# A change to a kernel

A Trainium2 kernel in raw Bass. Each change is traced through the code before it is run; then its result is given, and at the end why.

## The inputs

The reference program's inputs, by name, type and shape:

~~~text
x: float32 [2, 1024, 256]
fside_Bx1x1024x16_0: float32 [2, 1, 256, 16]
cond_1024: float32 [2, 256]
L0_cond_W: float32 [256, 256]
L0_cond_fc_bias: float32 [256]
L0_ffn_router_weight: float32 [256, 16]
L0_ffn_gate_up_proj: float32 [16, 256, 256]
L0_ffn_gate_up_proj_bias: float32 [16, 256]
L0_ffn_down_proj: float32 [16, 128, 256]
L0_ffn_down_proj_bias: float32 [16, 256]
~~~

## The kernel

This version passes the check below. Parts that the changes do not touch are left out, as marked.

~~~python
import math
import concourse.bass as bass
from concourse import mybir
from contextlib import ExitStack
FP32 = mybir.dt.float32
FP32R = mybir.dt.float32r
BF16 = mybir.dt.bfloat16
U32 = mybir.dt.uint32
I32 = mybir.dt.int32
ALU = mybir.AluOpType
ACT = mybir.ActivationFunctionType
AX = mybir.AxisListType
ALPHA, LIMIT = 1.702, 7.0
GLU_MAX = LIMIT / (1.0 + math.exp(-ALPHA * LIMIT))
def adaln_moe_ffn(nc, x, fside, cond, cond_w, fc_bias, router_w, gate_up, gate_up_bias, down, down_bias, out):
    P = 128
    B, S, H = x.shape
    R = fside.shape[3]
    E, _, F2 = gate_up.shape
    INTER = F2 // 2
    TOPK = 2
    T = B * S
    NT = T // P
    HC = H // P
    GT = 4
    NG = NT // GT
    GPB = NG // B
    MAX_BLOCKS = T * TOPK // P + E - 1
    PAIRS_IN_BODY = 4
    RING = 2 * PAIRS_IN_BODY
    ITERS = -(-MAX_BLOCKS // RING)
    NB = ITERS * RING
    REGION = T + P
    XROWS = E * REGION + P
    WE = 2
    WARM_START, WARM_W, WARM_GAP, WARM_BIAS, WARM_SPREAD, WARM_EXPERTS = 11, 4, 10, 16, 2, 4
    PARTS = ("hi", "lo")
    SPLIT_AT = (0, WE, 3 * WE, 5 * WE, E)
    SPLIT_AFTER = [range(SPLIT_AT[g], SPLIT_AT[g + 1], WE) for g in range(NG)]
    RW = H + 1
    SKIP = T * TOPK
# ... lines 42 to 44 left out
    xs = nc.dram_tensor("dispatched", (XROWS, RW), FP32, kind="Internal").ap()
    rs = nc.dram_tensor("pair_results", (T * TOPK, H), FP32, kind="Internal").ap()
    rs_v = rs.rearrange("(k t p) h -> p k t h", p=P, k=TOPK)
    ctx = ExitStack()
    with ctx:
        def sb(name, shape, dt=FP32):
            return ctx.enter_context(nc.sbuf_tensor(name, shape, dt))
        def sem(name):
            return ctx.enter_context(nc.semaphore(name))
        x_sb = sb("x_sb", [P, NT, H])
        fs_nat = sb("fs_nat", [P, B, HC, R])
        fcb = sb("fcb", [P, HC])
# ... lines 57 to 74 left out
        ebase = sb("ebase", [P, E])
        iota_blk = sb("iota_blk", [E1, NB])
        iota_cnt = sb("iota_cnt", [E1, NT])
        ecol = sb("ecol", [E1, 4])
        pad = sb("pad", [P, RW])
        room = sb("room", [P, 3, 2 * 2 * INTER])
# ... lines 81 to 85 left out
        cbias = sb("cbias", [P, B, HC])
        yrow = sb("yrow", [P, NT, RW])
        lg = sb("lg", [P, NT, E])
        top = sb("top", [P, NT, 8])
        topi = sb("topi", [P, NT, 8], U32)
        mask = sb("mask", [P, GT, TOPK, E])
        multi = sb("multi", [P, GT, E1], BF16)
        gsum = sb("gsum", [P, NG, E1], BF16)
        rbase = sb("rbase", [P, GT, E])
        prod = sb("prod", [P, GT, TOPK, E])
        slot = sb("slot", [P, NT, TOPK], U32)
        ldif = sb("ldif", [P, NT])
        score = sb("score", [P, TOPK, NT])
        chosen = wT[:, :, :].rearrange("p c h -> p (c h)")[:, 0:NT * TOPK * E].rearrange(
            "p (t k e) -> p t k e", t=NT, k=TOPK)
        weff_room = weff[:, :, :, :].rearrange("p b c h -> p (b c h)")
        dense = weff_room[:, 0:NT * E].rearrange("p (t e) -> p t e", t=NT)
        dense3 = weff_room[:, NT * E:4 * NT * E].rearrange("p (t n e) -> p t n e", t=NT, n=3)
        cnt = sb("cnt", [E1, 1])
        over = sb("over", [E1, NT])
        nblk = sb("nblk", [E1, 1])
        cexc = sb("cexc", [E1, 1])
        cinc = sb("cinc", [E1, 1])
        base = sb("base", [E1, 1])
        started = sb("started", [E1, NB])
        owner = sb("owner", [E1, NB])
        rowat = sb("rowat", [E1, NB])
        rowown = sb("rowown", [E1, NB])
        table = sb("table", [1, 2, NB], I32)
        yg = sb("yg", [P, RING, RW])
        idx = sb("idx", [P, RING], U32)
        ygT = {part: sb(f"ygT_{part}", [P, 2, 2, HC, P], FP32R) for part in PARTS}
        glu, up1, act = (room[:, n, :].rearrange("p (b j f) -> p b j f", b=2, j=2) for n in range(3))
        gub = sb("gub", [P, 2, 2, F2])
        actT = {part: sb(f"actT_{part}", [P, 2, 2, P], FP32R) for part in PARTS}
        res = sb("res", [P, RING, H])
        xT = yg[:, :, :].rearrange("p a b -> p (a b)")[:, 0:2 * HC * GT * P].rearrange(
            "p (b c s) -> p b c s", b=2, c=HC)
        scoreT = [ygT[part][0:3 * E].rearrange("e a b c s -> e (a b c s)") for part in PARTS]
        yT = res[:, :, :].rearrange("p a b -> p (a b)").rearrange("p (b c s) -> p b c s", b=2, c=HC)
        def second(t):
            return yg[:, t, 0:H] if t < RING else res[:, t - RING, :]
        bank = [ctx.enter_context(nc.psum_tensor(f"bank{i}", [P, 512], FP32)) for i in range(8)]
        s_ident0 = sem("s_ident0")
        s_ident = sem("s_ident")
        s_const = sem("s_const")
        s_pad = sem("s_pad")
        s_dest = sem("s_dest")
        s_side_in = sem("s_side_in")
        s_w_in = sem("s_w_in")
        s_bias_in = sem("s_bias_in")
        s_router_in = sem("s_router_in")
        s_x = [sem(f"s_x{g}") for g in range(NG)]
        s_w = [sem(f"s_w{n}") for n in range(E // WE)]
        s_whi = sem("s_whi")
        s_wlo = sem("s_wlo")
        s_bsplit = sem("s_bsplit")
        s_db3 = sem("s_db3")
        s_ups = sem("s_ups")
        s_gub2 = sem("s_gub2")
        s_sel = sem("s_sel")
        s_gu_bias_ps = sem("s_gu_bias_ps")
        s_gu_bias = sem("s_gu_bias")
        s_gub = sem("s_gub")
        s_wT_ps = sem("s_wT_ps")
        s_wT = sem("s_wT")
        s_side_ps = sem("s_side_ps")
        s_eb = sem("s_eb")
        s_prefill = sem("s_prefill")
        s_fsT_ps = sem("s_fsT_ps")
        s_fsT = sem("s_fsT")
        s_weff = sem("s_weff")
        s_cbias = sem("s_cbias")
        s_xT_ps = sem("s_xT_ps")
        s_xT = sem("s_xT")
        s_xT_act = sem("s_xT_act")
        s_cond = sem("s_cond")
        s_yT = sem("s_yT")
        s_lg_ps = sem("s_lg_ps")
        s_lg = sem("s_lg")
        s_yn_ps = sem("s_yn_ps")
        s_yn = sem("s_yn")
        s_gsum = sem("s_gsum")
        s_multi = sem("s_multi")
        s_rank = sem("s_rank")
        s_slot = sem("s_slot")
        s_v = sem("s_v")
        s_first = [[sem(f"s_first{g}_{h}") for h in range(2)] for g in range(NG)]
        s_second = sem("s_second")
        s_cnt = sem("s_cnt")
        s_nblk = sem("s_nblk")
        s_pre = sem("s_pre")
        s_own = sem("s_own")
        s_tab_ps = sem("s_tab_ps")
        s_table = sem("s_table")
        s_yg = [sem(f"s_yg{u}") for u in range(PAIRS_IN_BODY)]
        s_ygT_ps = sem("s_ygT_ps")
        s_yhi = sem("s_yhi")
        s_ylo = sem("s_ylo")
        s_gu = sem("s_gu")
        s_glu = sem("s_glu")
        s_act = sem("s_act")
        s_actT_ps = sem("s_actT_ps")
        s_ahi = sem("s_ahi")
        s_alo = sem("s_alo")
        s_dn = sem("s_dn")
        s_res = sem("s_res")
        s_stored = [sem(f"s_stored{u}") for u in range(PAIRS_IN_BODY)]
        s_idx = sem("s_idx")
        s_up1 = sem("s_up1")
        s_back = [[sem(f"s_back{k}_{g}") for g in range(NG)] for k in range(TOPK)]
        s_score = sem("s_score")
        s_ldif = sem("s_ldif")
        s_dense = sem("s_dense")
        s_scoreT_ps = sem("s_scoreT_ps")
        s_scoreT = sem("s_scoreT")
        s_db_ps = sem("s_db_ps")
        s_db = sem("s_db")
        s_part = sem("s_part")
        s_sum = sem("s_sum")
        s_out = sem("s_out")
        xT_ps = [bank[c] for c in range(HC)]
        cond_ps = [bank[2 + c] for c in range(HC)]
# ... lines 209 to 218 left out
        def need(eng, semaphore, value):
            if not isinstance(value, int) or value > 0:
                eng.wait_ge(semaphore, value)
        def table_values(engine, row, start, n, top_value):
            return nc.values_load_multi_w_load_instructions(
                table[0:1, row, bass.ds(start, n)], engines=[engine], min_val=0, max_val=top_value,
                skip_runtime_bounds_check_because="the table's rows and experts come from counts that sum to "
                                                  "the number of pairs, whatever the inputs")[1]
        halves = [[range(t, t + GT // 2) for t in (g * GT, g * GT + GT // 2)] for g in range(NG)]
        def first_choices_placed(engine, g):
            for h in range(2):
                engine.wait_ge(s_first[g][h], 16 * GT // 2)
        def xT_copies(g, c):
            return g * HC + c + (1 if g == 0 and c == 0 else 0)
        def earlier(i, u, n):
            return (i, u - n) if u >= n else (i - 1, u - n + PAIRS_IN_BODY)
        @block.sync
        def _(sp):
            sp.dma_start(fs_nat[:, :, :, :], fside.rearrange("b a (c p) r -> p (b a) c r", p=P)).then_inc(s_side_in, 16)
            sp.dma_start(w_nat[:, :, :], cond_w.rearrange("(c p) i -> p c i", p=P)).then_inc(s_w_in, 16)
            def load_x(g):
                sp.dma_start(x_sb[:, g * GT:(g + 1) * GT, :], x_v[:, g * GT:(g + 1) * GT, :]).then_inc(s_x[g], 16)
            load_x(0)
            sp.dma_start(fcb[:, :], fc_bias.rearrange("(c p) -> p c", p=P),
                         allow_slow_non_contiguous=True).then_inc(s_bias_in, 16)
            for b in range(B):
                sp.dma_start(cnd[:, b, :], cond[b, :].rearrange("(c p) -> p c", p=P),
                             allow_slow_non_contiguous=True).then_inc(s_bias_in, 16)
            load_x(1)
            sp.dma_start(rw[:, :, :], router_w.rearrange("(c p) e -> p c e", p=P)).then_inc(s_router_in, 16)
            for g in range(2, NG):
                load_x(g)
            sp.dma_start(braw[:, 0, :], gate_up_bias).then_inc(s_eb, 16)
            sp.dma_start(braw[:, 1, :], down_bias).then_inc(s_eb, 16)
            def load_weights(e):
                gu, dn = slice(e * HC * F2, (e + WE) * HC * F2), slice(e * H, (e + WE) * H)
                sp.dma_start(wgu_raw[:, gu].rearrange("p (e c f) -> p (e c) f", c=HC, f=F2),
                             gate_up[e:e + WE, :, :].rearrange("e (c p) f -> p (e c) f", p=P)
                             ).then_inc(s_w[e // WE], 16)
                sp.dma_start(wd_raw[:, dn].rearrange("p (e h) -> p e h", h=H),
                             down[e:e + WE, :, :].rearrange("e p h -> p e h")).then_inc(s_w[e // WE], 16)
            def prefill(e, n):
                sp.dma_start(xs[e * REGION:(e + n) * REGION, :].rearrange("(e r) c -> r e c", r=REGION)[0:P, :, :],
                             pad[:, :].unsqueeze(1).broadcast_to([P, n, RW])).then_inc(s_prefill, 16)
            for e in range(0, 4 * WE, WE):
                load_weights(e)
            sp.wait_ge(s_pad, 2)
            prefill(0, E // 4)
            first_choices_placed(sp, 0)
            load_weights(4 * WE)
            prefill(E // 4, E // 4)
            sp.wait_ge(s_bsplit, 2)
            for n, part in enumerate(("hi", "lo", "hi")):
                sp.dma_start(db3[n * E:(n + 1) * E, :].bitcast(FP32),
                             bsplit[part][:, 1, :].bitcast(FP32)).then_inc(s_db3, 16)
            for n, part in enumerate(PARTS):
                sp.dma_start(gub2[n * E:(n + 1) * E, :].bitcast(FP32),
                             bsplit[part][:, 0, :].bitcast(FP32)).then_inc(s_gub2, 16)
            first_choices_placed(sp, 1)
            for e in range(5 * WE, 7 * WE, WE):
                load_weights(e)
            first_choices_placed(sp, 2)
            load_weights(7 * WE)
            prefill(E // 2, E // 4)
            first_choices_placed(sp, 3)
            prefill(3 * E // 4, E // 4)
            sp.dma_start(xs[E * REGION:XROWS, :], pad[:, :]).then_inc(s_prefill, 16)
            def load_blocks(i, rows=None):
                rows = rows or table_values(mybir.EngineType.SP, 0, i * RING, RING, XROWS - P)
                for r in range(RING):
                    if r % 2 == 0:
                        need(sp, s_idx, (i - 1) * PAIRS_IN_BODY + r // 2 + 1)
                    sp.dma_start(yg[:, r, :], xs[bass.ds(rows[r], P), :]).then_inc(s_yg[r // 2], 16)
            sp.wait_ge(s_table, 1)
            rows = table_values(mybir.EngineType.SP, 0, 0, RING, XROWS - P)
            sp.wait_ge(s_prefill, 16 * 5)
            sp.wait_ge(s_second, 16 * NT)
            load_blocks(0, rows)
            with sp.Fori(1, ITERS) as i:
                load_blocks(i)
            for u in range(PAIRS_IN_BODY):
                sp.wait_ge(s_stored[u], 32 * ITERS)
            for g in range(NG):
                ts = slice(g * GT, (g + 1) * GT)
                sp.dma_start(yrow[:, ts, 0:H], rs_v[:, 0, ts, :]).then_inc(s_back[0][g], 16)
                half, h0 = (yg[:, :, 0:H], g * GT) if g < NG // 2 else (res, g * GT - RING)
                sp.dma_start(half[:, h0:h0 + GT, :], rs_v[:, 1, ts, :]).then_inc(s_back[1][g], 16)
        @block.gpsimd
        def _(pool):
            nc.gpsimd.memset(ident[:, :], 0.0).then_inc(s_ident0, 1)
            pool.wait_ge(s_ident0, 1)
            nc.gpsimd.affine_select(out=ident[:, :], in_=ident[:, :], compare_op=ALU.not_equal, fill=1.0,
                                    base=0, pattern=[[-1, P]], channel_multiplier=1).then_inc(s_ident, 1)
            nc.gpsimd.memset(pad[:, 0:H], 0.0).then_inc(s_pad, 1)
            nc.gpsimd.iota(pad[:, H:RW].bitcast(I32), pattern=[[0, 1]], base=SKIP,
                           channel_multiplier=0).then_inc(s_pad, 1)
            nc.gpsimd.memset(tri[:, :], 1.0).then_inc(s_const, 1)
            nc.gpsimd.memset(trif[:, :], 1.0).then_inc(s_const, 1)
            nc.gpsimd.memset(ones_b[:, :], 1.0).then_inc(s_const, 1)
            nc.gpsimd.memset(ones_f[:, :], 1.0).then_inc(s_const, 1)
            nc.gpsimd.memset(ecol[:, :], 0.0).then_inc(s_const, 1)
            nc.gpsimd.iota(iota_e[:, :], pattern=[[1, E]], base=0, channel_multiplier=0,
                           allow_small_or_imprecise_dtypes=True).then_inc(s_const, 1)
            nc.gpsimd.iota(ebase[:, :], pattern=[[REGION, E]], base=P, channel_multiplier=0,
                           allow_small_or_imprecise_dtypes=True).then_inc(s_const, 1)
            nc.gpsimd.iota(iota_blk[:, :], pattern=[[1, NB]], base=0, channel_multiplier=0,
                           allow_small_or_imprecise_dtypes=True).then_inc(s_const, 1)
            nc.gpsimd.iota(iota_cnt[:, :], pattern=[[P, NT]], base=0, channel_multiplier=0,
                           allow_small_or_imprecise_dtypes=True).then_inc(s_const, 1)
            pool.wait_ge(s_const, 9)
            nc.gpsimd.affine_select(out=tri[:, :], in_=tri[:, :], compare_op=ALU.is_gt, fill=0.0,
                                    base=0, pattern=[[1, P]], channel_multiplier=-1).then_inc(s_const, 1)
            nc.gpsimd.affine_select(out=trif[:, :], in_=trif[:, :], compare_op=ALU.is_gt, fill=0.0,
                                    base=0, pattern=[[1, E1]], channel_multiplier=-1).then_inc(s_const, 1)
            nc.gpsimd.iota(ecol[:, 0:1], pattern=[[0, 1]], base=0, channel_multiplier=REGION,
                           allow_small_or_imprecise_dtypes=True).then_inc(s_const, 1)
            nc.gpsimd.affine_select(out=ecol[:, 1:2], in_=ecol[:, 1:2], compare_op=ALU.is_ge, fill=float(P),
                                    base=-E, pattern=[[0, 1]], channel_multiplier=1).then_inc(s_const, 1)
            nc.gpsimd.iota(ecol[:, 2:3], pattern=[[0, 1]], base=0, channel_multiplier=1,
                           allow_small_or_imprecise_dtypes=True).then_inc(s_const, 1)
            nc.gpsimd.affine_select(out=ecol[:, 3:4], in_=ecol[:, 3:4], compare_op=ALU.is_gt, fill=float(NB),
                                    base=E, pattern=[[0, 1]], channel_multiplier=-1).then_inc(s_const, 1)
            pool.wait_ge(s_const, 15)
            nc.gpsimd.affine_select(out=ecol[:, 2:3], in_=ecol[:, 2:3], compare_op=ALU.is_gt, fill=0.0,
                                    base=E, pattern=[[0, 1]], channel_multiplier=-1).then_inc(s_const, 1)
            nc.gpsimd.iota(yrow[:, :, H].bitcast(I32), pattern=[[P, NT]], base=0,
                           channel_multiplier=1).then_inc(s_dest, 1)
            def scatter(ts, k, done):
                for t in ts:
                    nc.gpsimd.indirect_dma_start(
                        out=xs, out_offset=bass.IndirectOffsetOnAxis(ap=slot[:, t, k:k + 1], axis=0),
                        in_=yrow[:, t, :], in_offset=None).then_inc(done, 16)
            pool.wait_ge(s_dest, 1)
            for g in range(NG):
# ... lines 353 to 356 left out
                for h in range(2):
                    pool.wait_ge(s_first[g][h], 16 * GT // 2)
                    dest = yrow[:, halves[g][h].start:halves[g][h].stop, H].bitcast(I32)
                    nc.gpsimd.tensor_scalar(dest, dest, float(T), None, ALU.add).then_inc(s_dest, 1)
                    pool.wait_ge(s_dest, 2 * g + h + 2)
                    scatter(halves[g][h], 1, s_second)
# ... lines 363 to 365 left out
            def store_blocks():
                for s in range(RING):
                    if s % 2 == 0:
                        pool.reg_add(pairs_wanted, pairs_wanted, 1)
                    pool.wait_ge(s_dest, 2 * NG + 1)
                    pool.wait_ge(s_res, pairs_wanted)
                    nc.gpsimd.indirect_dma_start(
                        out=rs, out_offset=bass.IndirectOffsetOnAxis(ap=idx[:, s:s + 1], axis=0),
                        in_=res[:, s, :], in_offset=None,
                        bounds_check=last_row, oob_is_err=False).then_inc(s_stored[s // 2], 16)
            with pool.Fori(0, ITERS):
                store_blocks()
        @block.scalar
        def _(act_e):
# ... lines 380 to 389 left out
            for g in range(NG):
# ... lines 391 to 396 left out
                for h in range(2):
                    act_e.wait_ge(s_yn_ps, 2 * g + h + 1)
                    t = g * GT + 2 * h
                    nc.scalar.activation(yrow[:, t:t + 2, 0:H], yn_ps[h], ACT.Copy).then_inc(s_yn, 1)
                if g == NG - 1:
                    act_e.wait_ge(s_ldif, 1)
                    nc.scalar.activation(score[:, 0, :], ldif[:, :], ACT.Sigmoid).then_inc(s_score, 1)
                    nc.scalar.activation(score[:, 1, :], ldif[:, :], ACT.Sigmoid, scale=-1.0).then_inc(s_score, 1)
                for e in SPLIT_AFTER[g]:
                    act_e.wait_ge(s_w[e // WE], 32)
# ... lines 407 to 418 left out
            def y_hi(p, u):
                act_e.wait_ge(s_ygT_ps, p + 1)
                need(act_e, s_gu, p - 1)
                nc.scalar.activation(ygT["hi"][:, u % 2], ygT_ps[u % 2], ACT.Copy).then_inc(s_yhi, 1)
            def act_hi(p, u):
                act_e.wait_ge(s_actT_ps, p + 1)
                need(act_e, s_dn, p - 1)
                nc.scalar.activation(actT["hi"][:, u % 2], actT_ps[u % 2], ACT.Copy).then_inc(s_ahi, 1)
            def gelu_sigmoid(p, u):
                act_e.wait_ge(s_gub, p + 1)
                need(act_e, s_act, p - 1)
                nc.scalar.activation(glu[:, u % 2], gub[:, u % 2, :, 0:F2:2],
                                     ACT.Gelu_apprx_sigmoid).then_inc(s_glu, 1)
            def copy_res(i, u):
                act_e.wait_ge(s_dn, i * PAIRS_IN_BODY + u + 1)
                nc.scalar.activation(res[:, 2 * u:2 * u + 2, :], dn_ps[u % 2], ACT.Copy).then_inc(s_res, 1)
            def copy_index(i, u):
                need(act_e, s_stored[u], 32 * i)
                nc.scalar.copy(idx[:, 2 * u:2 * u + 2], yg[:, 2 * u:2 * u + 2, H].bitcast(U32)).then_inc(s_idx, 1)
            def experts(i, first=False, last=False):
                for u in range(PAIRS_IN_BODY):
                    p = i * PAIRS_IN_BODY + u
                    if not (last and u == PAIRS_IN_BODY - 1):
                        y_hi(p + 1, u + 1)
                    if not (first and u == 0):
                        copy_index(*earlier(i, u, 1))
                    if not (first and u <= 2):
                        copy_res(*earlier(i, u, 3))
                    if not (first and u == 0):
                        act_hi(p - 1, u - 1)
                    gelu_sigmoid(p, u)
# ... lines 450 to 459 left out
            for t in range(0, NT, 2):
                act_e.wait_ge(s_sum, t + 2)
                act_e.dma_start(out_v[:, t:t + 2, :], x_sb[:, t:t + 2, :]).then_inc(s_out, 16)
            act_e.wait_ge(s_out, 16 * NT // 2)
        @block.tensor
        def _(pe):
            def warm_up(n, spare):
                for _ in range(n):
                    nc.tensor.transpose(spare[:, 0:P], ident[:, :], ident[:, :])
# ... lines 469 to 482 left out
            def side_product(b):
                pe.wait_ge(s_fsT, 2)
                for ic in range(HC):
                    last = nc.tensor.matmul(bank[6 + b][:, ic * H:(ic + 1) * H], fsTs[:, b, ic * P:(ic + 1) * P],
                                            fsT[:, b, :], start=True, stop=True)
                last.then_inc(s_side_ps, 1)
            def transpose_x(g):
                pe.wait_ge(s_x[g], 16)
                for c in range(HC):
                    if g == 1 and c == 1:
                        pe.wait_ge(s_xT_act, 1)
                    elif g >= 1:
                        pe.wait_ge(s_xT, xT_copies(g - 1, c))
                    for q in range(GT):
                        last = nc.tensor.transpose(xT_ps[c][:, q * P:(q + 1) * P],
                                                   x_sb[:, g * GT + q, c * P:(c + 1) * P], ident[:, :])
                    last.then_inc(s_xT_ps, 1)
            def cond_product(g):
                pe.wait_ge(s_xT, xT_copies(g, HC - 1))
                if g == 0:
                    pe.wait_ge(s_xT_act, 1)
                for oc in range(HC):
                    if g >= 1:
                        pe.wait_ge(s_yT, (g - 1) * HC + oc + 1)
                    for ic in range(HC):
                        last = nc.tensor.matmul(cond_ps[oc][:, :], weff[:, g // GPB, ic, oc * P:(oc + 1) * P],
                                                xT[:, g % 2, ic, :], start=(ic == 0), stop=(ic == HC - 1))
                    last.then_inc(s_cond, 1)
            def logits(g):
                pe.wait_ge(s_yT, (g + 1) * HC)
                if g >= 1:
                    pe.wait_ge(s_lg, g)
                for q in range(GT):
                    for c in range(HC):
                        last = nc.tensor.matmul(lg_ps[:, q, :], yT[:, g % 2, c, q * P:(q + 1) * P], rw[:, c, :],
                                                start=(c == 0), stop=(c == HC - 1))
                last.then_inc(s_lg_ps, 1)
            def y_by_token(g):
                for h in range(2):
                    if g >= 1:
                        pe.wait_ge(s_yn, 2 * (g - 1) + h + 1)
                    for j in range(2):
                        q = 2 * h + j
                        for c in range(HC):
                            last = nc.tensor.transpose(yn_ps[h][:, j, c * P:(c + 1) * P],
                                                       yT[:, g % 2, c, q * P:(q + 1) * P], ident[:, :])
                    last.then_inc(s_yn_ps, 1)
            def ranks(g):
                pe.wait_ge(s_gsum, g + 1)
                if g >= 1:
                    pe.wait_ge(s_slot, g)
                nc.tensor.matmul(rank_ps, tri[:, :], multi[:, :, 0:E], start=True, stop=False)
                for q in range(GT - 1):
                    n = GT - 1 - q
                    last = nc.tensor.matmul(rank_ps[:, q + 1:GT, :], ones_b[:, :],
                                            multi[:, q:q + 1, 0:E].broadcast_to([P, n, E]),
                                            start=False, stop=(g == 0 and q == GT - 2))
                for j in range(g):
                    last = nc.tensor.matmul(rank_ps, ones_b[:, :], gsum[:, j:j + 1, 0:E].broadcast_to([P, GT, E]),
                                            start=False, stop=(j == g - 1))
                last.then_inc(s_rank, 1)
# ... lines 544 to 551 left out
            pe.wait_ge(s_weff, B)
            pe.wait_ge(s_const, 16)
            for g in range(NG):
                logits(g)
                y_by_token(g)
                if g < NG - 1:
                    warm_up(WARM_GAP, bank[3])
                ranks(g)
                if g + 1 < NG:
                    cond_product(g + 1)
                if g + 2 < NG:
                    transpose_x(g + 2)
            pe.wait_ge(s_slot, NG)
            for g in range(NG):
                last = nc.tensor.matmul(bank[5][0:E1, 128:129], gsum[:, g, :], ones_b[:, 0:1],
                                        start=(g == 0), stop=(g == NG - 1))
            last.then_inc(s_cnt, 1)
            pe.wait_ge(s_nblk, 1)
            nc.tensor.matmul(bank[5][0:E1, 136:137], trif[:, :], nblk[:, :], start=True, stop=True).then_inc(s_pre, 1)
            pe.wait_ge(s_dense, 1)
            for t in range(NT):
                last = nc.tensor.transpose(scoreT_ps[t // GT][:, (t % GT) * P:(t % GT + 1) * P], dense3[:, t, :, :],
                                           ident[:, :])
                if t % GT == GT - 1:
                    last.then_inc(s_scoreT_ps, 1)
            pe.wait_ge(s_own, 1)
            nc.tensor.matmul(bank[5][0:1, 144:144 + NB], ones_f[:, 0:1], rowown[:, :], start=True, stop=True)
            nc.tensor.matmul(bank[5][0:1, 208:208 + NB], ecol[:, 2:3], owner[:, :],
                             start=True, stop=True).then_inc(s_tab_ps, 1)
            warm_up(WARM_BIAS, bank[4])
            pe.wait_ge(s_db3, 48)
            pe.wait_ge(s_yn, 2 * NG)
            pe.wait_ge(s_scoreT, NG)
            def spread_biases(n):
                if n >= 2:
                    pe.wait_ge(s_gu_bias, n - 1)
                    warm_up(WARM_SPREAD, bank[4 + n % 2])
                for j in range(2):
                    e = 2 * n + j
                    last = nc.tensor.matmul(bank[4 + n % 2][:, j * F2:(j + 1) * F2],
                                            sel[:, e:e + 1].broadcast_to([2 * E, P]), gub2[:, :],
                                            start=True, stop=True)
                last.then_inc(s_gu_bias_ps, 1)
            pe.wait_ge(s_gub2, 32)
            pe.wait_ge(s_sel, 1)
            pe.wait_ge(s_table, 1)
            for k in range(NT // 2):
                for n in range(k * E // NT, (k + 1) * E // NT):
                    spread_biases(n)
                if k >= 6:
                    pe.wait_ge(s_db, k - 5)
                for t in range(2 * k, 2 * k + 2):
                    last = nc.tensor.matmul(db_ps[k][:, t % 2, :],
                                            scoreT[t // RING][:, t % RING * P:(t % RING + 1) * P], db3[:, :],
                                            start=True, stop=True)
                last.then_inc(s_db_ps, 1)
            owners = table_values(mybir.EngineType.PE, 1, 0, RING, E - 1)
            pe.wait_ge(s_wlo, E // WE)
            pe.wait_ge(s_db, NT // 2 - 2)
            TERMS = (("hi", "hi"), ("hi", "lo"), ("lo", "hi"))
            def transpose_y(i, u):
                pe.wait_ge(s_yg[u], 32 * i + 32)
                for j in range(2):
                    for c in range(HC):
                        last = nc.tensor.transpose(ygT_ps[u % 2][:, j, c, :], yg[:, 2 * u + j, c * P:(c + 1) * P],
                                                   ident[:, :])
                last.then_inc(s_ygT_ps, 1)
            def gate_up_product(i, u, owners):
                pe.wait_ge(s_ylo, i * PAIRS_IN_BODY + u + 1)
                for j in range(2):
                    e = owners[j]
                    o = gu_ps[u % 2][:, j, :]
                    for c in range(HC):
                        for n, (yp, wp) in enumerate(TERMS):
                            last = nc.tensor.matmul(o, ygT[yp][:, u % 2, j, c, :],
                                                    wgu[wp][:, bass.ds(e * (HC * F2) + c * F2, F2)],
                                                    start=(c == 0 and n == 0),
                                                    stop=(c == HC - 1 and n == len(TERMS) - 1))
                last.then_inc(s_gu, 1)
            def transpose_act(i, u):
                pe.wait_ge(s_act, i * PAIRS_IN_BODY + u + 1)
                for j in range(2):
                    last = nc.tensor.transpose(actT_ps[u % 2][:, j, :], act[:, u % 2, j, :], ident[:, :])
                last.then_inc(s_actT_ps, 1)
            def down_product(i, u, owners):
                p = i * PAIRS_IN_BODY + u
                pe.wait_ge(s_alo, p + 1)
                need(pe, s_res, p - 1)
                for j in range(2):
                    e = owners[j]
                    o = dn_ps[u % 2][:, j, :]
                    for n, (ap, wp) in enumerate(TERMS):
                        last = nc.tensor.matmul(o, actT[ap][:, u % 2, j, :], wd[wp][:, bass.ds(e * H, H)],
                                                start=(n == 0), stop=(n == len(TERMS) - 1))
                last.then_inc(s_dn, 1)
            def experts(i, owners=None, first=False, last=False):
                end = PAIRS_IN_BODY - 1
                back = 0 if first else 4
                owners = owners or table_values(mybir.EngineType.PE, 1, i * RING - back, RING + back, E - 1)
                for u in range(PAIRS_IN_BODY):
                    if u < end:
                        transpose_y(i, u + 1)
                    elif not last:
                        transpose_y(i + 1, 0)
                    at = back + 2 * u
                    gate_up_product(i, u, owners[at:at + 2])
                    if not (first and u == 0):
                        transpose_act(*earlier(i, u, 1))
                    if first and u == 2:
                        pe.wait_ge(s_db, NT // 2)
                    if not (first and u <= 1):
                        down_product(*earlier(i, u, 2), owners[at - 4:at - 2])
# ... lines 664 to 674 left out
        def _(dve):
            own_steps = [0]
            def after(ins):
                own_steps[0] += 1
                ins.then_inc(s_v, 1)
                dve.wait_ge(s_v, own_steps[0])
            dve.wait_ge(s_fsT, 1)
            nc.vector.tensor_scalar(fsTs[:, :, :], fsT[:, :, :], 1.0 / (H * R), None, ALU.mult).then_inc(s_fsT, 1)
            def add_side(b):
                dve.wait_ge(s_side_ps, b + 1)
                dve.wait_ge(s_wT, 1)
                nc.vector.tensor_tensor(weff[:, b, :, :], bank[6 + b][:, :].rearrange("p (c h) -> p c h", c=HC),
                                        wT[:, :, :], ALU.add).then_inc(s_weff, 1)
            def split_biases():
                dve.wait_ge(s_eb, 32)
                ups = braw[:, 0, 1:F2:2]
                nc.vector.tensor_scalar(ups, ups, 1.0, None, ALU.add).then_inc(s_ups, 1)
                dve.wait_ge(s_ups, 1)
                nc.vector.tensor_copy(bsplit["hi"][:, :, :], braw[:, :, :]).then_inc(s_bsplit, 1)
                dve.wait_ge(s_bsplit, 1)
                nc.vector.tensor_tensor(bsplit["lo"][:, :, :], braw[:, :, :], bsplit["hi"][:, :, :].bitcast(FP32),
                                        ALU.subtract).then_inc(s_bsplit, 1)
                nc.vector.tensor_tensor(sel[:, :], ident[0:2 * E, 0:E], ident[0:2 * E, E:2 * E],
                                        ALU.add).then_inc(s_sel, 1)
            def split_weights(experts):
                for e in experts:
                    dve.wait_ge(s_whi, 2 * (e // WE + 1))
                    gu, dn = slice(e * HC * F2, (e + WE) * HC * F2), slice(e * H, (e + WE) * H)
                    nc.vector.tensor_tensor(wgu["lo"][:, gu], wgu_raw[:, gu], wgu["hi"][:, gu].bitcast(FP32),
                                            ALU.subtract)
                    nc.vector.tensor_tensor(wd["lo"][:, dn], wd_raw[:, dn], wd["hi"][:, dn].bitcast(FP32),
                                            ALU.subtract).then_inc(s_wlo, 1)
            def copy_xT(g):
                for c in range(HC if g else 1):
                    dve.wait_ge(s_xT_ps, g * HC + c + 1)
                    if g >= 2:
                        dve.wait_ge(s_cond, (g - 1) * HC)
                    nc.vector.tensor_copy(xT[:, g % 2, c, :], xT_ps[c][:, :]).then_inc(s_xT, 1)
            def choose(g):
                ts = slice(g * GT, (g + 1) * GT)
                dve.wait_ge(s_lg_ps, g + 1)
                nc.vector.tensor_copy(lg[:, ts, :], lg_ps).then_inc(s_lg, 1)
                dve.wait_ge(s_lg, g + 1)
                for t in range(g * GT, (g + 1) * GT):
# ... lines 719 to 729 left out
                with nc.allow_low_precision("counts up to 8 are exact"):
                    nc.vector.tensor_reduce(gsum[:, g, :], multi[:, :, :].rearrange("p t e -> p e t"),
                                            axis=AX.X, op=ALU.add).then_inc(s_gsum, 1)
            def place(g):
                ts = slice(g * GT, (g + 1) * GT)
                dve.wait_ge(s_rank, g + 1)
                after(nc.vector.tensor_tensor(rbase[:, :, :], rank_ps,
                                              ebase[:, :].unsqueeze(1).broadcast_to([P, GT, E]), ALU.add))
                after(nc.vector.tensor_tensor(prod[:, :, :, :], mask[:, :, :, :],
                                              rbase[:, :, :].unsqueeze(2).broadcast_to([P, GT, TOPK, E]), ALU.mult))
                with nc.allow_low_precision("row numbers are integers below 2^24"):
                    nc.vector.tensor_reduce(slot[:, ts, :], prod[:, :, :, :], axis=AX.X, op=ALU.add).then_inc(s_slot, 1)
            add_side(0)
            copy_xT(0)
            dve.wait_ge(s_bias_in, 16 * (1 + B))
            for b in range(B):
                last = nc.vector.tensor_tensor(cbias[:, b, :], cnd[:, b, :], fcb[:, :], ALU.add)
            last.then_inc(s_cbias, 1)
            add_side(1)
# ... lines 749 to 762 left out
            dve.wait_ge(s_cnt, 1)
            after(nc.vector.tensor_copy(cnt[:, :], bank[5][0:E1, 128:129]))
            after(nc.vector.tensor_scalar(over[:, :], iota_cnt[:, :], cnt[:, 0:1], None, ALU.is_lt))
            after(nc.vector.tensor_reduce(nblk[:, :], over[:, :], axis=AX.X, op=ALU.add))
            nc.vector.tensor_tensor(nblk[:, :], nblk[:, :], ecol[:, 3:4], ALU.add).then_inc(s_nblk, 1)
            every = [P, NT, TOPK, E]
            after(nc.vector.tensor_tensor(chosen[:, :, :, :], topi[:, :, 0:TOPK].unsqueeze(3).broadcast_to(every),
                                          iota_e[:, :].unsqueeze(1).unsqueeze(1).broadcast_to(every), ALU.is_equal))
            dve.wait_ge(s_score, 2)
            after(nc.vector.tensor_tensor(chosen[:, :, :, :], chosen[:, :, :, :],
                                          score[:, :, :].rearrange("p k t -> p t k").unsqueeze(3).broadcast_to(every),
                                          ALU.mult))
            after(nc.vector.tensor_tensor(dense[:, :, :], chosen[:, :, 0, :], chosen[:, :, 1, :], ALU.add))
            nc.vector.tensor_copy(dense3[:, :, 0, :].bitcast(FP32R), dense[:, :, :])
            after(nc.vector.tensor_copy(dense3[:, :, 1, :].bitcast(FP32R), dense[:, :, :]))
            nc.vector.tensor_tensor(dense3[:, :, 2, :], dense[:, :, :], dense3[:, :, 0, :],
                                    ALU.subtract).then_inc(s_dense, 1)
            late = SPLIT_AFTER[NG - 1]
            split_weights(late[0:1])
            dve.wait_ge(s_pre, 1)
            after(nc.vector.tensor_copy(cexc[:, :], bank[5][0:E1, 136:137]))
            after(nc.vector.tensor_tensor(cinc[:, :], cexc[:, :], nblk[:, :], ALU.add))
            after(nc.vector.tensor_tensor(base[:, :], cexc[:, :], ecol[:, 1:2], ALU.mult))
            after(nc.vector.tensor_tensor(base[:, :], base[:, :], cnt[:, :], ALU.add))
            after(nc.vector.tensor_tensor(base[:, :], base[:, :], ecol[:, 0:1], ALU.add))
            after(nc.vector.tensor_scalar(started[:, :], iota_blk[:, :], cexc[:, 0:1], None, ALU.is_ge))
            after(nc.vector.scalar_tensor_tensor(owner[:, :], iota_blk[:, :], cinc[:, 0:1], started[:, :],
                                                 ALU.is_lt, ALU.mult))
            after(nc.vector.tensor_scalar(rowat[:, :], iota_blk[:, :], ecol[:, 1:2], base[:, 0:1],
                                          ALU.mult, ALU.subtract))
            nc.vector.scalar_tensor_tensor(rowown[:, :], rowat[:, :], -1.0, owner[:, :],
                                           ALU.mult, ALU.mult).then_inc(s_own, 1)
            split_weights(late[1:2])
            dve.wait_ge(s_tab_ps, 1)
            after(nc.vector.tensor_copy(table[0:1, 0, :], bank[5][0:1, 144:144 + NB]))
            nc.vector.tensor_copy(table[0:1, 1, :], bank[5][0:1, 208:208 + NB]).then_inc(s_table, 1)
            split_weights(late[2:])
            for k in range(NT // 2):
                dve.wait_ge(s_db_ps, k + 1)
                xk = x_sb[:, 2 * k:2 * k + 2, :]
                nc.vector.tensor_tensor(xk, xk, db_ps[k], ALU.add).then_inc(s_db, 1)
            def y_lo(p, u):
                dve.wait_ge(s_yhi, p + 1)
                nc.vector.tensor_tensor(ygT["lo"][:, u % 2], ygT_ps[u % 2], ygT["hi"][:, u % 2].bitcast(FP32),
                                        ALU.subtract).then_inc(s_ylo, 1)
            def act_lo(p, u):
                dve.wait_ge(s_ahi, p + 1)
                nc.vector.tensor_tensor(actT["lo"][:, u % 2], actT_ps[u % 2], actT["hi"][:, u % 2].bitcast(FP32),
                                        ALU.subtract).then_inc(s_alo, 1)
            def add_bias(p, u, owners):
                dve.wait_ge(s_gu, p + 1)
                for j in range(2):
                    last = nc.vector.tensor_tensor(gub[:, u % 2, j, :], gu_ps[u % 2][:, j, :],
                                                   gu_bias[:, bass.ds(owners[j] * F2, F2)], ALU.add)
                last.then_inc(s_gub, 1)
            def activate(p, u):
                b = u % 2
                dve.wait_ge(s_gub, p + 1)
                nc.vector.tensor_scalar(up1[:, b], gub[:, b, :, 1:F2:2], 1.0 - LIMIT, 1.0 + LIMIT,
                                        ALU.max, ALU.min).then_inc(s_up1, 1)
                dve.wait_ge(s_up1, p + 1)
                dve.wait_ge(s_glu, p + 1)
                need(dve, s_actT_ps, p - 1)
                nc.vector.scalar_tensor_tensor(act[:, b], glu[:, b], GLU_MAX, up1[:, b],
                                               ALU.min, ALU.mult).then_inc(s_act, 1)
            def experts(i, first=False, last=False):
                owners = table_values(mybir.EngineType.DVE, 1, i * RING, RING, E - 1)
                for u in range(PAIRS_IN_BODY):
                    p = i * PAIRS_IN_BODY + u
                    if not (last and u == PAIRS_IN_BODY - 1):
                        y_lo(p + 1, u + 1)
                    add_bias(p, u, owners[2 * u:2 * u + 2])
                    if not (first and u == 0):
                        act_lo(p - 1, u - 1)
                    activate(p, u)
            y_lo(0, 0)
            dve.wait_ge(s_gu_bias, E // 2)
            experts(0, first=True)
            with dve.Fori(1, ITERS - 1) as i:
                experts(i)
            experts(ITERS - 1, last=True)
            act_lo(ITERS * PAIRS_IN_BODY - 1, PAIRS_IN_BODY - 1)
            for g in range(NG):
                for k in range(TOPK):
                    dve.wait_ge(s_back[k][g], 16)
                    for t in range(g * GT, (g + 1) * GT):
                        r = second(t) if k else yrow[:, t, 0:H]
                        last = nc.vector.scalar_tensor_tensor(x_sb[:, t, :], r, score[:, k, t:t + 1],
                                                              x_sb[:, t, :], ALU.mult, ALU.add)
                        if k == TOPK - 1:
                            last.then_inc(s_sum, 1)
                    if k == 0:
                        last.then_inc(s_part, 1)
                        dve.wait_ge(s_part, g + 1)
_INS = ["x", "fside_Bx1x1024x16_0", "cond_1024", "L0_cond_W", "L0_cond_fc_bias", "L0_ffn_router_weight",
        "L0_ffn_gate_up_proj", "L0_ffn_gate_up_proj_bias", "L0_ffn_down_proj", "L0_ffn_down_proj_bias"]
def kernel(**inputs):
    import numpy as np
    import concourse.bacc as bacc
    from concourse.bass_utils import run_bass_kernel_spmd
    nc = bacc.Bacc("TRN2", target_bir_lowering=False, num_devices=1)
    arrays, args = {}, []
    for name in _INS:
        a = np.ascontiguousarray(inputs[name])
        arrays[f"in_{name}"] = a
        args.append(nc.dram_tensor(f"in_{name}", a.shape, mybir.dt.from_np(a.dtype), kind="ExternalInput").ap())
    shape = inputs["x"].shape
    out = nc.dram_tensor("out", shape, FP32, kind="ExternalOutput").ap()
    adaln_moe_ffn(nc, *args, out)
    r = run_bass_kernel_spmd(nc, [arrays], core_ids=[0])
    return r.results[0]["out"]
~~~

## The check

Each version is built for the chip and then run in the instruction-level simulator with its race detector on. The run must end, and the outputs must be finite and agree with the reference within bounds. A version can fail by a data race, a semaphore race, a deadlock, NaN or inf, wrong values, a read of memory that it has not written, or a refusal by the build. The simulator fills memory that was never written with NaN and refuses most reads of bytes that still belong to an earlier tile.

## Change 1, to the kernel above

~~~diff
--- before.py
+++ after.py
@@ -112,6 +112,8 @@
         rowat = sb("rowat", [E1, NB])
         rowown = sb("rowown", [E1, NB])
         table = sb("table", [1, 2, NB], I32)
+        filled = sb("filled", [1, PAIRS_IN_BODY])
+        landed = sb("landed", [1, PAIRS_IN_BODY], I32)
         yg = sb("yg", [P, RING, RW])
         idx = sb("idx", [P, RING], U32)
         ygT = {part: sb(f"ygT_{part}", [P, 2, 2, HC, P], FP32R) for part in PARTS}
@@ -123,8 +125,6 @@
             "p (b c s) -> p b c s", b=2, c=HC)
         scoreT = [ygT[part][0:3 * E].rearrange("e a b c s -> e (a b c s)") for part in PARTS]
         yT = res[:, :, :].rearrange("p a b -> p (a b)").rearrange("p (b c s) -> p b c s", b=2, c=HC)
-        def second(t):
-            return yg[:, t, 0:H] if t < RING else res[:, t - RING, :]
         bank = [ctx.enter_context(nc.psum_tensor(f"bank{i}", [P, 512], FP32)) for i in range(8)]
         s_ident0 = sem("s_ident0")
         s_ident = sem("s_ident")
@@ -178,6 +178,7 @@
         s_own = sem("s_own")
         s_tab_ps = sem("s_tab_ps")
         s_table = sem("s_table")
+        s_landed = sem("s_landed")
         s_yg = [sem(f"s_yg{u}") for u in range(PAIRS_IN_BODY)]
         s_ygT_ps = sem("s_ygT_ps")
         s_yhi = sem("s_yhi")
@@ -296,13 +297,19 @@
             load_blocks(0, rows)
             with sp.Fori(1, ITERS) as i:
                 load_blocks(i)
+            sp.wait_ge(s_landed, 1)
+            wanted = [sp.value_load(landed[0:1, u:u + 1], min_val=32, max_val=32 * ITERS)
+                      for u in range(PAIRS_IN_BODY)]
+            for u in range(PAIRS_IN_BODY):
+                sp.wait_ge(s_stored[u], wanted[u])
+            for k in range(TOPK):
+                for g in range(NG):
+                    if k == 1:
+                        sp.wait_ge(s_part, g + 1)
+                    ts = slice(g * GT, (g + 1) * GT)
+                    sp.dma_start(yrow[:, ts, 0:H], rs_v[:, k, ts, :]).then_inc(s_back[k][g], 16)
             for u in range(PAIRS_IN_BODY):
                 sp.wait_ge(s_stored[u], 32 * ITERS)
-            for g in range(NG):
-                ts = slice(g * GT, (g + 1) * GT)
-                sp.dma_start(yrow[:, ts, 0:H], rs_v[:, 0, ts, :]).then_inc(s_back[0][g], 16)
-                half, h0 = (yg[:, :, 0:H], g * GT) if g < NG // 2 else (res, g * GT - RING)
-                sp.dma_start(half[:, h0:h0 + GT, :], rs_v[:, 1, ts, :]).then_inc(s_back[1][g], 16)
         @block.gpsimd
         def _(pool):
             nc.gpsimd.memset(ident[:, :], 0.0).then_inc(s_ident0, 1)
@@ -576,7 +583,8 @@
                     last.then_inc(s_scoreT_ps, 1)
             pe.wait_ge(s_own, 1)
             nc.tensor.matmul(bank[5][0:1, 144:144 + NB], ones_f[:, 0:1], rowown[:, :], start=True, stop=True)
-            nc.tensor.matmul(bank[5][0:1, 208:208 + NB], ecol[:, 2:3], owner[:, :],
+            nc.tensor.matmul(bank[5][0:1, 208:208 + NB], ecol[:, 2:3], owner[:, :], start=True, stop=True)
+            nc.tensor.matmul(bank[5][0:1, 272:272 + NB], ecol[:, 1:2], owner[:, :],
                              start=True, stop=True).then_inc(s_tab_ps, 1)
             warm_up(WARM_BIAS, bank[4])
             pe.wait_ge(s_db3, 48)
@@ -794,8 +802,12 @@
                                            ALU.mult, ALU.mult).then_inc(s_own, 1)
             split_weights(late[1:2])
             dve.wait_ge(s_tab_ps, 1)
+            nc.vector.tensor_reduce(
+                filled[:, :], bank[5][0:1, 272:272 + NB].rearrange("p (i u s) -> p u i s", i=ITERS, s=2)[:, :, :, 0],
+                axis=AX.X, op=ALU.add)
             after(nc.vector.tensor_copy(table[0:1, 0, :], bank[5][0:1, 144:144 + NB]))
             nc.vector.tensor_copy(table[0:1, 1, :], bank[5][0:1, 208:208 + NB]).then_inc(s_table, 1)
+            nc.vector.tensor_scalar(landed[:, :], filled[:, :], 32.0 / P, None, ALU.mult).then_inc(s_landed, 1)
             split_weights(late[2:])
             for k in range(NT // 2):
                 dve.wait_ge(s_db_ps, k + 1)
@@ -842,18 +854,18 @@
                 experts(i)
             experts(ITERS - 1, last=True)
             act_lo(ITERS * PAIRS_IN_BODY - 1, PAIRS_IN_BODY - 1)
-            for g in range(NG):
-                for k in range(TOPK):
+            for k in range(TOPK):
+                for g in range(NG):
                     dve.wait_ge(s_back[k][g], 16)
+                    if k == 1:
+                        dve.wait_ge(s_part, g + 1)
                     for t in range(g * GT, (g + 1) * GT):
-                        r = second(t) if k else yrow[:, t, 0:H]
-                        last = nc.vector.scalar_tensor_tensor(x_sb[:, t, :], r, score[:, k, t:t + 1],
+                        last = nc.vector.scalar_tensor_tensor(x_sb[:, t, :], yrow[:, t, 0:H], score[:, k, t:t + 1],
                                                               x_sb[:, t, :], ALU.mult, ALU.add)
-                        if k == TOPK - 1:
+                        if k == 1:
                             last.then_inc(s_sum, 1)
                     if k == 0:
                         last.then_inc(s_part, 1)
-                        dve.wait_ge(s_part, g + 1)
 _INS = ["x", "fside_Bx1x1024x16_0", "cond_1024", "L0_cond_W", "L0_cond_fc_bias", "L0_ffn_router_weight",
         "L0_ffn_gate_up_proj", "L0_ffn_gate_up_proj_bias", "L0_ffn_down_proj", "L0_ffn_down_proj_bias"]
 def kernel(**inputs):
~~~

### Trace

1. The hunks in order.
   - New SBUF tensors `filled` [1,4] FP32 and `landed` [1,4] I32.
   - `second(t)` goes.
   - New semaphore `s_landed`.
   - SP tail: waits on `s_stored[u]` for loaded values, brings both choices back into `yrow` (k=1 behind `s_part`), then makes the full waits on `s_stored`.
   - PE: a third matmul into bank 5, columns 272 onward; `s_tab_ps` moves to it.
   - DVE: a reduce into `filled` and a scale into `landed`.
   - DVE tail: k outside g, both choices read from `yrow`.

2. Sizes. With T=2048 and E=16 (`SPLIT_AT` ends 10, E and `load_weights(7 * WE)` is the last): NT=16, NG=4, MAX_BLOCKS=32+15=47, RING=8, ITERS=6, NB=48. The columns are 144..191, 208..255 and 272..319, disjoint and inside 512 fp32. SBUF grows by 32 bytes per partition before padding; part of the allocation list is left out, so no total can be formed.

3. What does the new matmul compute? `ecol[:, 1:2]` starts at 0, and `affine_select` with `is_ge`, base -E, multiplier 1 keeps 0 at row 16 and fills 128.0 in rows 0..15. `ecol[:, 3:4]` adds 48 to row 16 of `nblk`, so row 16 owns every block after the real ones. The product is therefore 128 for a real block and 0 for a filler. PE waited for `s_const` at 16, and `owner` is complete before `s_own` is raised. Operand shapes match the neighbouring matmul with `ecol[:, 2:3]`.

4. Does its `start=True` damage columns 144 or 208? The Trainium skill's PSUM page says it clears written-bits over the bank and quadrants, not data. All three are one-matmul groups, so nothing later accumulates there. Matmuls complete in program order, so the single `s_tab_ps` increment on the last covers all three.

5. Is bank 5 reused while `filled` is still being read? `spread_biases(1)` writes bank 5 after `pe.wait_ge(s_table, 1)`. On DVE the order is the reduce, the row-0 copy under `after`, then the row-1 copy that raises `s_table`. DVE is a strict FIFO, and `after` waits for the copy behind the reduce, so the reduce has finished before row 1 starts. `landed` reads only SBUF. Closed.

6. Does `landed` read a stale `filled`? A same-engine read needs more than program order. Between writer and reader stand the row-0 copy, its wait on `s_v`, and the row-1 copy. Waiting for an op behind the reduce on that FIFO covers the reduce. Closed by `after(nc.vector.tensor_copy(table[0:1, 0, :], ...))`.

7. Reduce shape: [1,48] as (i=6,u=4,s=2) becomes [1,4,6,2], and index 0 of the last gives [1,4,6]; X sums over i, giving [1,4]. It has one PSUM input and FP32 output. Block 8i+2u is the even block of pair u, matching `rows[r]` from `i * RING`. The scale 32/128=0.25 turns 128c into 32c, exact in I32.

8. Real blocks number 32 to 47 and are contiguous from 0. With 32: c=4 for each u, so 128. With 37 (0..36): evens 32, 34 and 36 give c=5,5,5,4 for u=0..3. Block 36 is real and 37 filler, so the pair is counted. With 47: block 46 is even, so c=6 for u=3, value 192. All lie in `min_val=32, max_val=192`. A pair whose odd block is real always has a real even block. No real block escapes.

9. Could `wait_ge(s_stored[u], 32c)` be met by increments of a later round? Two stores per round share the semaphore, 16 each, but the wait is at a round boundary. For i=1, u=0: Pool's store waits `s_res` at 5, which needs `copy_res(1,0)`. ACT issued `copy_index(1,0)` before it, waiting for `s_stored[0]` at 32. For i=4 that wait asks 128, and for i=5 160. Since `copy_index(i,u)` comes two slots before `copy_res(i,u)`, round i's increments begin only after all 32i have arrived. The value 32c means rounds 0..c-1 have landed. Closed by `need(act_e, s_stored[u], 32 * i)`.

10. SP can now read `rs` while the filler stores of later rounds are in flight. Do those stores touch `rs`? Filler rows start at E*REGION, because row 16 has `ecol[:,1]`=0 and base 16*REGION+`cnt`. How `multi` column 16 is filled is in left-out lines, but the passing table uses the same `rowat`; `XROWS - P` equals E*REGION, so the stated range permits no higher start. Pad rows hold `SKIP`=4096, `rs` has 4096 rows, and `bounds_check=last_row, oob_is_err=False` drops row 4096 provided `last_row` is 4095; its assignment is left out, but a larger limit would already put row 4096 outside `rs` in the passing kernel. No byte is written.

11. Could a detector charge such a store with all of `rs`? A test lies in the printed code: `prefill(E // 4, E // 4)` writes `xs` from SP while Pool's scatter of second choices runs with nothing ordering the two, over disjoint rows. An accounting by whole tensor would flag that already. The fillers therefore add no conflicting rows.

12. `landed` and SP: DVE raises `s_landed` once, on the instruction that writes it, and SP waits for 1 before `value_load`. The four loads read written I32 words. Waiting on a register value has a printed form in `pool.wait_ge(s_res, pairs_wanted)`. Whether `value_load` accepts exactly these arguments is not shown in the kernel.

13. `yrow` reuse. The k=0 load overwrites columns 0:H; their earlier readers are the scatters. SP has passed `first_choices_placed` for g=0..3 and `s_second` at 16*16. The k=1 load of g=0 waits `s_part` at 1, raised by the last of DVE's four k=0 reads for g=0, in FIFO order; g=3 waits for 4. Column H is untouched, and `yrow[:, ts, 0:H]` is refilled before `s_back[1][g]` reaches 16.

14. `x_sb` at k=1, g=0 reads what k=0 wrote: DVE waits `s_part` at 1. At g=3 it waits for 4. Each `s_back[k][g]` carries one DMA. `s_sum` rises by one per t from 1 to 16, only at k=1, matching ACT's waits for t+2.

15. Cycle? SP issues all four k=0 loads without waiting on DVE; DVE finishes its experts, consumes them, then SP issues k=1. ACT's copies in the expert rounds and Pool's stores do not wait on SP's tail. The last waits for 192 need filler stores, and each filler DMA still completes its semaphore, as the replaced waits required. No cycle. The removed reads of `yg` and `res` leave no user of `second`.

16. Weighing. The riskiest new access is the read of `rs` beside filler stores. It is closed by the 32c wait with ACT's `need(act_e, s_stored[u], 32 * i)` and by the skipped `SKIP` rows. What remains is the builder's form of `value_load` and the detector's handling of skipped rows, neither of which shows a fault in the printed lines. The forecast is a pass.

Verdict before the run: it passes the check (chance of passing: 87 in 100).

### Result

The version passed the check. It also gave the right result on a Trainium2 chip.

## Why change 1 passed

A near version failed with a data race:

~~~text
PsumBankConflict: PSUM bank conflict (core 0): PE WRITE(bank5) and the earlier DVE READ(bank5) both use PSUM bank 5, partitions 0-31, and nothing orders them: the earlier instruction is DVE instruction #114 and engine PE is only synchronized with DVE instructions through #113.
Prior Instruction I-2405 : DVE TensorReduce out=[dt.float32@filled_set:[[4, 1], [1, 4]]] in=[dt.float32@bank5_set+272:[[512, 1], [2, 4], [8, 6]]] op=AluOpType.add axis=AxisListType.X  update:S[s_v]++1
[cut]
~~~

From that version to this one:

~~~diff
--- before.py
+++ after.py
@@ -299,7 +299,8 @@
                 load_blocks(i)
             sp.wait_ge(s_landed, 1)
+            wanted = [sp.value_load(landed[0:1, u:u + 1], min_val=32, max_val=32 * ITERS)
+                      for u in range(PAIRS_IN_BODY)]
             for u in range(PAIRS_IN_BODY):
-                wanted = sp.value_load(landed[0:1, u:u + 1], min_val=32, max_val=32 * ITERS)
-                sp.wait_ge(s_stored[u], wanted)
+                sp.wait_ge(s_stored[u], wanted[u])
             for k in range(TOPK):
                 for g in range(NG):
@@ -802,9 +803,9 @@
             split_weights(late[1:2])
             dve.wait_ge(s_tab_ps, 1)
+            nc.vector.tensor_reduce(
+                filled[:, :], bank[5][0:1, 272:272 + NB].rearrange("p (i u s) -> p u i s", i=ITERS, s=2)[:, :, :, 0],
+                axis=AX.X, op=ALU.add)
             after(nc.vector.tensor_copy(table[0:1, 0, :], bank[5][0:1, 144:144 + NB]))
             nc.vector.tensor_copy(table[0:1, 1, :], bank[5][0:1, 208:208 + NB]).then_inc(s_table, 1)
-            after(nc.vector.tensor_reduce(
-                filled[:, :], bank[5][0:1, 272:272 + NB].rearrange("p (i u s) -> p u i s", i=ITERS, s=2)[:, :, :, 0],
-                axis=AX.X, op=ALU.add))
             nc.vector.tensor_scalar(landed[:, :], filled[:, :], 32.0 / P, None, ALU.mult).then_inc(s_landed, 1)
             split_weights(late[2:])
~~~

The easiest place to break is bank 5. PE refills it: `spread_biases(1)` writes `bank[4 + n % 2]`, and its release is `pe.wait_ge(s_table, 1)`. Every DVE read of bank 5 must therefore finish before `s_table` rises. Here the reduce into `filled` stands before `after(nc.vector.tensor_copy(table[0:1, 0, :], ...))`. DVE is a strict FIFO, and the wait on that later copy holds back the row-1 copy that carries `.then_inc(s_table, 1)`.

The near version placed the reduce after that increment. Its message names the DVE TensorReduce at `bank5_set+272` as instruction #114, with PE synchronized only through #113, and a PE write to bank 5. #113 matches the row-1 copy. The `after` around the reduce raised only `s_v`, on which DVE waits and PE does not. The PE write is likely `spread_biases(1)`, since its line is cut. Columns 272 to 319 do not overlap the table columns, but the rule goes by bank and quadrant. That comes from the message ("use PSUM bank 5, partitions 0-31"), and the Trainium skill's PSUM page states the same: two different engines that access one bank × quadrant at the same time collide, even at disjoint columns. The near version on a chip: not run.

The early read of `rs` also holds: `wanted[u]` is 32c, and `need(act_e, s_stored[u], 32 * i)` keeps round c's increments behind it.

The trace in hindsight. The forecast was right. Step 5 decided it: it named `spread_biases(1)`, `pe.wait_ge(s_table, 1)` and the reduce standing ahead of the increment, exactly what the near version lacked. Step 16 ranks the `rs` read as riskiest, while the near run broke at bank 5.

Recounted: NB=48; c=5,5,5,4 for 37 blocks; top wait 192; message strides [2, 4] and [8, 6] agree with step 7.

The pass settles step 12's doubt about `value_load`, and shows that the detector did not object to skipped rows (steps 10 and 11). Step 10 rested on the left-out `last_row` and on column 16 of `multi`; step 9 on the left-out start value of `pairs_wanted`.

To carry over. When a change adds a read of a PSUM bank that another engine later refills, check that the read completes before the existing increment that releases the bank, even if its columns are disjoint. A wait on the reader's own semaphore does not order the other engine.
